# Batched truncated-Fourier filtering, mode mixing and Gaussian-blurred inverse transform

A Trainium2 kernel in raw Bass, and a series of changes to it. Each change is traced through the code, then its result is given.

The sync engine streams eight images through a three-slot ring `x_ring`. For each image the tensor engine forms a truncated Fourier spectrum by matmul in two stages, with vector-engine transposes between them; the scalar engine builds a Tanh-gated filter `kb`, the vector engine multiplies spectrum by filter, and gpsimd blurs the mode sums along the batch into `acc`, except that the vector engine adds the last image's share. After all images, one block of matmuls mixes channels per mode with `w_sb`. A second loop then turns, expands and blurs each image back to rows in PSUM banks, and the scalar and vector engines copy alternate chunks into `rows`, which the sync engine stores. The five instruction streams are ordered only by counting semaphores such as `s1_done`, `parts_done`, `f_done`, `rows_act` and `rows_dve`.

## The inputs

The reference program's inputs, by name, type and shape:

~~~text
x: float32 [8, 32, 128, 128]
L0_conv_conv_w: float32 [72, 32]
L0_conv_bn_gamma: float32 [72]
L0_conv_bn_beta: float32 [72]
L0_conv_bn_mean: float32 [72]
L0_conv_bn_var: float32 [72]
L0_conv_lamb_l: float32 [32]
L0_conv_lamb_h: float32 [32]
L0_conv_inside_all: float32 [32, 1, 1]
L1_conv_w1: float32 [32, 32, 20, 20]
~~~

## The kernel

This version passes the check below.

~~~python
from contextlib import ExitStack
import numpy as np
import concourse.bass as bass
from concourse import mybir
N, C, H = 8, 32, 128
MODES = 20
GROUPS, TAPS = 8, 9
J, Q, S = 4, 3, 2
SQ = S * Q
PLANE = SQ * MODES
HALFP = Q * MODES
HALF = 33
NW = 2 * HALF
NF = MODES + 1
TRIPLES = 12
BPAD = 32
REACH = 4
LOWER = 12
SLOTS = 12
EDGE = SLOTS - 1
LANES = MODES + 1
MAIN = EDGE * LANES
NTAB = MAIN + 9
FILTERS = GROUPS * TAPS
KROWS = 80
FREQ = ([2, 1, 0, 19, 18, 3, 4, 5, 15, 16, 17], [6, 7, 8, 12, 13, 14, 9, 10, 11, None, None])
FORWARD = ((2, -1), (5, 1), (0, 1), (6, 1))
MIRROR = ((2, 1), (10, -1), (5, -1), (8, -1))
DC_SLOT = 2
O_LT = 0
O_RU = O_LT + 2 * 64
O_BT = O_RU + 4 * 64
O_L = O_BT + N * N
O_EYE = O_L + 6 * 64
O_EX = O_EYE + 4 * C
O_TW = O_EX + J * PLANE
O_LH = O_TW + NW
O_TURN = O_LH + 3 * H
NC128 = O_TURN + S * Q * C
P_TAB = 0
P_OWN = 4 * NTAB
P_LH = P_OWN + 3 * C
P_BN = P_LH + 3 * C
NPAR = P_BN + 4
def frequency(s, j, q):
    a = min(Q * j + q, MODES // 2)
    return a if s == 0 else (MODES - a) % MODES
def column(s, b):
    return b if s == 0 else (MODES - b) % MODES
def channel_order():
    return np.array([2 * (g * 8 + t * 4 + i) + e for t in range(2) for g in range(2)
                     for e in range(2) for i in range(4)])
def gaussian():
    k = np.exp(-0.5 * np.arange(-REACH, REACH + 1, dtype=np.float32) ** 2)
    return (k / k.sum()).astype(np.float64)
def blur_matrix(n):
    k = gaussian()
    m = np.zeros((n, n))
    for o in range(n):
        for i in range(2 * REACH + 1):
            m[o, min(max(o + i - REACH, 0), n - 1)] += k[i]
    return m
def constants():
    th = 2 * np.pi / H
    h = np.arange(H)
    edge = np.zeros((2, H))
    edge[0, 1], edge[0, H - 1] = 1, -1
    edge[1, H - 2], edge[1, 0] = 1, -1
    taps = [(di, dj) for di in (-1, 0, 1) for dj in (-1, 0, 1)]
    lt = np.zeros((H, 2, 32))
    for half in range(2):
        for k, a in enumerate(FREQ[half]):
            if a is not None:
                lt[:, 0, half * SLOTS + k] = np.cos(th * a * h)
                lt[:, 1, half * SLOTS + k] = np.sin(th * a * h)
        lt[:, 0, half * SLOTS + EDGE] = edge[half]
    lt = np.tile(lt.reshape(H // 2, 2 * 64), (2, 1))
    ru = np.zeros((2, H, 2, 32))
    for lane in range(LANES):
        c, sn = np.cos(th * (lane % MODES) * h), np.sin(th * (lane % MODES) * h)
        ru[0, :, 0, lane], ru[1, :, 0, lane] = c, -sn
        ru[0, :, 1, lane], ru[1, :, 1, lane] = -sn, -c
    for e in range(2):
        ru[0, :, 0, LANES + e] = edge[e]
        ru[1, :, 1, LANES + e] = edge[e]
    ru = ru.reshape(2, 4, 32, 64).transpose(0, 2, 1, 3).reshape(64, 4 * 64)
    ru = np.tile(ru, (2, 1))
    ls = np.zeros((2, 2, 32, 6, 2, 32 * 2))
    for half in range(2):
        for ri in range(2):
            unit = 1 if ri == 0 else 1j
            for dj in (-1, 0, 1):
                for b in range(MODES):
                    eb = np.exp(1j * th * b)
                    terms = [(b, unit * eb ** dj)]
                    if ri == 0 and dj:
                        terms.append((LANES, 1) if dj < 0 else (LANES + 1, eb))
                    for lane, z in terms:
                        w = z * np.conj(eb)
                        f = (np.real(z), w.imag, -w.real) if half == 0 else (w.imag, np.real(z), -np.imag(z))
                        for k in range(3):
                            ls[half, ri, lane, dj + 1, 0, k * MODES + b] = f[k]
            unit = 1 if ri == 0 else -1j
            for di in (-1, 0, 1):
                for e in range(2):
                    for k0, a in enumerate(FREQ[half]):
                        if a is None:
                            continue
                        ea = np.exp(1j * th * a)
                        z = unit * ea ** di
                        w = z * np.conj(ea)
                        f = (np.real(z), w.imag, -w.real) if e == 0 else (w.imag, np.real(z), -np.imag(z))
                        for k in range(3):
                            ls[half, ri, e * EDGE + k0, 3 + di + 1, 1, k * MODES + a] = f[k]
    lsum = np.stack([ls[..., i, 0 if i < 3 else 1, :] for i in range(6)], -2).reshape(128, 6 * 64)
    eye = np.zeros((2, 2, C, 2, 2, C))
    for half in range(2):
        for sign in range(2):
            eye[half, :, :, half, sign, :] = np.eye(C) * (1 - 2 * sign)
    eye = eye.reshape(128, 4 * C)
    phi = lambda a: np.array([1, np.cos(th * a), np.sin(th * a)])
    ex = np.zeros((128, J, 2, Q, MODES))
    for j in range(J):
        half, (at, step) = j // 2, FORWARD[j]
        for q in range(Q):
            a0 = FREQ[half][at + step * q]
            for b0 in range(MODES):
                for (a, b), sign in (((a0, b0), (1, 1)), (((MODES - a0) % MODES, (MODES - b0) % MODES), (-1, 1))):
                    for k in range(3):
                        for pl in range(2):
                            ex[k * MODES + b, j, pl, q, b0] += sign[pl] * phi(a)[k]
                            ex[64 + k * MODES + a, j, pl, q, b0] += sign[pl] * phi(b)[k]
    ex = ex.reshape(128, J * PLANE)
    tab = np.zeros((KROWS, 2, 2, NTAB))
    for half in range(2):
        for k0, a in enumerate(FREQ[half]):
            if a is None:
                continue
            for lane in range(LANES):
                b = lane % MODES
                ea, eb = np.exp(1j * th * a), np.exp(1j * th * b)
                g = 1 - 1j * np.conj(ea) * np.conj(eb)
                at = k0 * LANES + lane
                for t, (di, dj) in enumerate(taps):
                    z = g * ea ** di * eb ** dj
                    tab[t:FILTERS:TAPS, half, 0, at] = z.real
                    tab[t:FILTERS:TAPS, half, 1, at] = -z.imag
                tab[FILTERS, half, 0, at], tab[FILTERS, half, 1, at] = g.real, -g.imag
                if a == 0 and b == 0:
                    tab[FILTERS + 1, half, 0, at] = 1
        for t, (di, dj) in enumerate(taps):
            if di == (-1, 1)[half]:
                tab[t:FILTERS:TAPS, half, :, MAIN + dj + 1] = 1
            if dj:
                tab[t:FILTERS:TAPS, half, :, MAIN + 3 + (0 if dj < 0 else 3) + di + 1] = 1
    kept = np.concatenate([np.arange(HALF), np.arange(H - HALF, H)])
    tw = np.zeros((2, 2, BPAD, H))
    for b in range(MODES):
        tw[0, 0, b], tw[0, 1, b] = np.cos(th * h * b), -np.sin(th * h * (b + 1))
        tw[1, 0, b], tw[1, 1, b] = -np.sin(th * h * b), -np.cos(th * h * (b + 1))
    rows = blur_matrix(H)
    tw = (tw.reshape(128, H) @ rows.T)[:, kept] * (0.5 / (H * H))
    tw[:, HALF] = 0
    lh = np.zeros((3, 128, H))
    for s in range(3):
        for a in range(MODES + 1):
            lh[s, s * NF + a] = rows @ np.cos(th * h * a)
            lh[s, 64 + s * NF + a] = rows @ np.sin(th * h * a)
    wide = np.zeros((128, NC128), np.float32)
    order = np.arange(C).reshape(C // 2, 2).T.reshape(-1)
    wide[:, O_LT:O_RU] = lt
    wide[:, O_RU:O_BT] = ru
    wide[:, O_BT:O_L] = blur_matrix(N).T.reshape(1, -1)
    wide[:, O_L:O_EYE] = lsum
    wide[:, O_EYE:O_EX] = eye
    wide[:, O_EX:O_TW] = ex
    wide[:, O_TW:O_LH] = tw
    wide[:, O_LH:O_TURN] = lh.reshape(3, 128, H // 2, 2).transpose(1, 0, 3, 2).reshape(128, -1)
    for s in range(S):
        for q in range(Q):
            at = O_TURN + (s * Q + (q if s == 0 else Q - 1 - q)) * C
            wide[q * C:(q + 1) * C, at:at + C] = blur_matrix(C).T[:, order]
    narrow = np.zeros((KROWS, P_LH), np.float32)
    narrow[:, P_TAB:P_OWN] = tab.reshape(KROWS, -1)
    group = channel_order() // (C // GROUPS)
    narrow[:FILTERS, P_OWN:P_OWN + C] = (np.arange(FILTERS) // TAPS)[:, None] == group[None]
    narrow[FILTERS, P_OWN + C:P_OWN + 2 * C] = 1
    narrow[FILTERS + 1, P_OWN + 2 * C:P_LH] = -1
    return wide, narrow
def hartley_conv_kernel(nc, x, wide, narrow, conv_wt, mix_w, out):
    fp32 = mybir.dt.float32
    ALU = mybir.AluOpType
    ACT = mybir.ActivationFunctionType
    HC = C // 2
    RING = 3
    def view(ap, *dims):
        return bass.AP(tensor=ap.tensor, offset=ap.offset, ap=[ap.ap[0], *[list(d) for d in dims]])
    def from_(n, least):
        return not isinstance(n, int) or n >= least
    ctx = ExitStack()
    with ctx:
        def sb(name, shape):
            return ctx.enter_context(nc.sbuf_tensor(name, shape, fp32))
        def sem(name):
            return ctx.enter_context(nc.semaphore(name))
        x_ring = sb("x_ring", [128, RING, HC, 2, H])
        k_wide = sb("k_wide", [128, NC128])
        k_tab = sb("k_tab", [KROWS, NPAR])
        conv_sb = sb("conv_sb", [C, FILTERS])
        w_sb = sb("w_sb", [128, S * Q * MODES, C])
        y_sb = sb("y_sb", [128, 2, 8, 4, 32])
        spec = sb("spec", [128, 2, SLOTS, 32])
        prod = sb("prod", [128, 2, EDGE, LANES])
        edges = sb("edges", [128, 6, 32])
        edges_t = sb("edges_t", [128, 6, C])
        basis = sb("basis", [128, C])
        bn = sb("bn", [KROWS, 6])
        gain = sb("gain", [KROWS, 3, C])
        gmask = sb("gmask", [KROWS, C])
        lf = sb("lf", [96, 1])
        warm = sb("warm", [KROWS, 1])
        kb = sb("kb", [KROWS, C])
        parts = sb("parts", [128, 2, 2, HALFP])
        spread = sb("spread", [128, N, PLANE])
        acc = sb("acc", [128, N, PLANE])
        idle = sb("idle", [128, 256])
        mixin = sb("mixin", [128, HALFP, J, 3, N])
        mixed = sb("mixed", [Q * C, N, S * J, BPAD])
        modes = sb("modes", [128, 2, (C + 2) * NF + 1])
        cols = sb("cols", [128, 2, TRIPLES, NW])
        rows = sb("rows", [128, 2, C // 2, 2, H])
        ps = ctx.enter_context(nc.psum_tensor("ps", [128, 8, 512], fp32))
        tables_in, turn_in, filter_in, sums_in, rest_in = map(
            sem, ("tables_in", "turn_in", "filter_in", "sums_in", "rest_in"))
        weights_in = [sem(f"weights_in{i}") for i in range(2)]
        x_in = [sem(f"x_in{i}") for i in range(2 * RING)]
        idle_ready, cleared = sem("idle_ready"), sem("cleared")
        s1_done, y_out, s2_done, spec_out = map(sem, ("s1_done", "y_out", "s2_done", "spec_out"))
        setup, root_done, logit_done, lf_done, kb_done, coef_done = map(
            sem, ("setup", "root_done", "logit_done", "lf_done", "kb_done", "coef_done"))
        edge_done, edges_out, prod_done, basis_done, basis_out, sums_done, parts_done = map(
            sem, ("edge_done", "edges_out", "prod_done", "basis_done", "basis_out", "sums_done", "parts_done"))
        spread_done, acc_done, last_share = map(sem, ("spread_done", "acc_done", "last_share"))
        zeroed, mixin_dve, mixin_act, mix_done, mixed_act, mixed_dve = map(
            sem, ("zeroed", "mixin_dve", "mixin_act", "mix_done", "mixed_act", "mixed_dve"))
        gaps_zero, turned, modes_act, modes_dve, t_done, cols_act, cols_dve = map(
            sem, ("gaps_zero", "turned", "modes_act", "modes_dve", "t_done", "cols_act", "cols_dve"))
        f_done, rows_act, rows_dve = map(sem, ("f_done", "rows_act", "rows_dve"))
        out_done = [sem(f"out_done{i}") for i in range(2)]
        B_Z, B_COEF, B_SMALL = 4, 6, 7
        AT_LOGIT, AT_BASIS, AT_SUM = 0, 16, 64
        B_T, B_F = 3, (5, 6, 7)
        B_TURN, B_MIX = 1, 5
        def const(offset, *dims):
            return view(k_wide[:, offset:offset + 1], *dims)
        block = ctx.enter_context(nc.Block())
        CHUNKS = [(s, r, 6 if s == 0 else 5) for s in range(3) for r in range(2)]
        PLACED = (1, 1, 2, 2, 3, 3)
        ROUND = 3
        @block.sync
        def _(sp):
            by_pair = x.rearrange("n (i e) (k r) w -> n (e k) i (r w)", e=2, r=2)
            def load(n, g):
                u = n % RING
                if n >= RING:
                    sp.wait_ge(s1_done, 2 * (n - RING) + g + 1)
                sp.dma_start(x_ring[:, u, 8 * g:8 * g + 8, :, :].rearrange("p i r w -> p i (r w)"),
                             by_pair[n, :, 8 * g:8 * g + 8, :]).then_inc(x_in[2 * u + g], 16)
            load(0, 0)
            sp.dma_start(k_wide[:, O_RU:O_BT], wide[:, O_RU:O_BT]).then_inc(turn_in, 16)
            load(0, 1)
            load(1, 0)
            sp.dma_start(k_tab[:, :], narrow).then_inc(filter_in, 16)
            sp.dma_start(conv_sb[:, :], conv_wt).then_inc(filter_in, 16)
            load(1, 1)
            sp.dma_start(k_wide[:, O_BT:O_TW], wide[:, O_BT:O_TW]).then_inc(sums_in, 16)
            load(2, 0)
            load(2, 1)
            part = S * Q * MODES // 2
            for n in range(3, N):
                for g in range(2):
                    load(n, g)
                if n < 5:
                    cut = slice((n - 3) * part, (n - 2) * part)
                    sp.dma_start(w_sb[:, cut, :], mix_w[:, cut, :]).then_inc(weights_in[n - 3], 16)
                if n == 5:
                    sp.dma_start(k_wide[:, O_TW:], wide[:, O_TW:]).then_inc(rest_in, 16)
            to_pair = out.rearrange("n (k g) h w -> n k (g h w)", g=2).rearrange("n k (q e) -> n q k e", e=2 * H)
            def store(n, u):
                for s in range(3):
                    sp.wait_ge(rows_act, n * ROUND + PLACED[2 * s])
                    sp.wait_ge(rows_dve, n * ROUND + PLACED[2 * s])
                    pairs = to_pair[bass.ds(n, 1), :, s:HC:3, :].rearrange("a q k e -> q (a k) e")
                    sp.dma_start(pairs, rows[:, u, s:HC:3, :, :].rearrange("q k r w -> q k (r w)")
                                 ).then_inc(out_done[u], 16)
            for n in range(2):
                store(n, n)
            with sp.Fori(1, N // 2) as it:
                for u in range(2):
                    store(it * 2 + u, u)
            for u in range(2):
                sp.wait_ge(out_done[u], 48 * (N // 2))
        @block.tensor
        def _(pe):
            def keep_busy(count):
                for _ in range(count):
                    nc.tensor.matmul(ps[:, 0, 0:256], idle[:, 0:128], idle[:, :], start=True, stop=True)
            def stage1(n, g):
                u = n % RING
                pe.wait_ge(x_in[2 * u + g], 16 * (n // RING + 1))
                if n > 0:
                    pe.wait_ge(y_out, 2 * (n - 1) + g + 1)
                for r in range(2):
                    for e in range(2):
                        rows_in = slice(64 * e, 64 * e + 64)
                        for t in range(2):
                            last = nc.tensor.matmul(ps[64 * t:64 * t + 64, 2 * g + e, :],
                                                    k_wide[rows_in, O_LT + 64 * r:O_LT + 64 * r + 64],
                                                    x_ring[rows_in, u, 8 * g + 4 * t:8 * g + 4 * t + 4, r, :],
                                                    start=(r == 0), stop=(r == 1))
                last.then_inc(s1_done, 1)
            def stage2(n, g):
                if n == 0 and g == 0:
                    pe.wait_ge(turn_in, 16)
                pe.wait_ge(y_out, 2 * n + g + 1)
                if n > 0 and g == 0:
                    pe.wait_ge(spec_out, n)
                for block_w in range(4):
                    for t in range(2):
                        rows_in = slice(64 * t, 64 * t + 64)
                        for half in range(2):
                            last = nc.tensor.matmul(
                                view(ps[64 * half:64 * half + 64, B_Z + t, 8 * g:8 * g + 1], (1, 8), (16, SLOTS)),
                                k_wide[rows_in, O_RU + 64 * block_w:O_RU + 64 * block_w + 64],
                                y_sb[rows_in, g, :, block_w, half * SLOTS:(half + 1) * SLOTS],
                                start=(block_w == 0), stop=(block_w == 3))
                last.then_inc(s2_done, 1)
            def logits(n):
                if n == 0:
                    pe.wait_ge(filter_in, 32)
                pe.wait_ge(spec_out, n + 1)
                if n > 0:
                    pe.wait_ge(parts_done, n)
                nc.tensor.matmul(ps[0:FILTERS, B_SMALL, AT_LOGIT:AT_LOGIT + 1], conv_sb[:, :],
                                 spec[0:C, n % 2, DC_SLOT, 0:1], start=True, stop=True).then_inc(logit_done, 1)
            def coefficients(n):
                pe.wait_ge(kb_done, n + 1)
                if n > 0:
                    pe.wait_ge(prod_done, n)
                for quad in range(4):
                    last = nc.tensor.matmul(ps[32 * quad:32 * quad + 32, B_COEF, 0:NTAB], kb[:, :],
                                            k_tab[:, P_TAB + quad * NTAB:P_TAB + (quad + 1) * NTAB],
                                            start=True, stop=True)
                last.then_inc(coef_done, 1)
            def edge_sums(n):
                if n == 0:
                    pe.wait_ge(sums_in, 16)
                pe.wait_ge(edges_out, n + 1)
                for k in range(3):
                    for side in range(2):
                        i = 3 * side + k
                        last = nc.tensor.matmul(ps[64 * side:64 * side + 64, B_SMALL, AT_BASIS:AT_BASIS + C],
                                                const(O_L + 64 * i, (1, 64)), edges_t[:, i, :],
                                                start=(k == 0), stop=(k == 2))
                last.then_inc(basis_done, 1)
            def mode_sums(n):
                pe.wait_ge(prod_done, n + 1)
                pe.wait_ge(basis_out, n + 1)
                u = n % 2
                def out_at(j, lo, hi):
                    return ps[32 * j:32 * j + 32, B_SMALL, AT_SUM + lo:AT_SUM + hi]
                def plus_minus(half, sign):
                    return const(O_EYE + (half * 2 + sign) * C, (1, C))
                for j in range(J):
                    at, step = FORWARD[j]
                    nc.tensor.matmul(out_at(j, 0, PLANE), plus_minus(j // 2, 0),
                                     view(prod[:, u, at, 0:1], (0, 2), (step * LANES, Q), (1, MODES)),
                                     start=True, stop=False)
                for pl in range(2):
                    for j in range(J):
                        at, step = MIRROR[j]
                        nc.tensor.matmul(out_at(j, pl * HALFP, (pl + 1) * HALFP), plus_minus(j // 2, 1 - pl),
                                         view(prod[:, u, at, MODES:MODES + 1], (step * LANES, Q), (-1, MODES)),
                                         start=False, stop=False)
                for j in range(J):
                    last = nc.tensor.matmul(out_at(j, 0, PLANE), basis[:, :], const(O_EX + j * PLANE, (1, PLANE)),
                                            start=False, stop=True)
                last.then_inc(sums_done, 1)
            pe.wait_ge(idle_ready, 1)
            keep_busy(6)
            pe.wait_ge(tables_in, 16)
            for n in range(N):
                stage1(n, 0)
                if n > 1:
                    edge_sums(n - 2)
                if n > 0:
                    stage2(n - 1, 1)
                if n > 1:
                    mode_sums(n - 2)
                stage1(n, 1)
                if n > 0:
                    logits(n - 1)
                stage2(n, 0)
                if n > 0:
                    coefficients(n - 1)
            stage2(N - 1, 1)
            edge_sums(N - 2)
            mode_sums(N - 2)
            logits(N - 1)
            keep_busy(2)
            coefficients(N - 1)
            keep_busy(3)
            edge_sums(N - 1)
            mode_sums(N - 1)
            pe.wait_ge(rest_in, 16)
            keep_busy(8)
            for half in weights_in:
                pe.wait_ge(half, 16)
            pe.wait_ge(mixin_dve, 1)
            pe.wait_ge(mixin_act, 1)
            for b in range(MODES):
                for q in range(Q):
                    at = (b % 8) * 2 * J * N
                    for s in range(S):
                        last = nc.tensor.matmul(
                            view(ps[q * C:(q + 1) * C, B_MIX + b // 8, at:at + 1], (1, 2 * J * N)),
                            w_sb[:, (s * Q + q) * MODES + b, :],
                            mixin[:, q * MODES + b, :, 1 - s:3 - s, :], start=(s == 0), stop=(s == 1))
                if b % 8 == 7 or b == MODES - 1:
                    last.then_inc(mix_done, 1)
            def turn(n):
                if from_(n, 1):
                    pe.wait_ge(modes_act, n)
                    pe.wait_ge(modes_dve, n)
                for s in range(S):
                    for j in range(J):
                        here = [q for q in range(Q) if (Q * j + q <= MODES // 2 if s == 0
                                                        else 0 < Q * j + q < MODES // 2)]
                        a = Q * j + here[0] if s == 0 else MODES - (Q * j + here[-1])
                        first = here[0] if s == 0 else Q - 1 - here[-1]
                        size = len(here) * C
                        for quad in range(4):
                            to = a + quad % 2
                            bank, slot = (0, to) if to < LOWER else (1, to - LOWER)
                            last = nc.tensor.matmul(
                                ps[32 * quad:32 * quad + 32, B_TURN + bank, slot * C:slot * C + size],
                                mixed[:, n, s * J + j, :],
                                k_wide[0:Q * C, O_TURN + (s * Q + first) * C:O_TURN + (s * Q + first) * C + size],
                                start=True, stop=True)
                last.then_inc(turned, 1)
            def await_modes(n):
                pe.wait_ge(modes_act, n + 1)
                pe.wait_ge(modes_dve, n + 1)
                if from_(n, 1):
                    pe.wait_ge(cols_act, n)
                    pe.wait_ge(cols_dve, n)
            def to_columns(n, u):
                for t in range(TRIPLES):
                    first = t // 6 * HC + t % 6 * 3
                    for half in (slice(0, 64), slice(64, 128)):
                        last = nc.tensor.matmul(ps[half, B_T + t // 6, (t % 6) * NW:(t % 6 + 1) * NW],
                                                modes[half, u, first * NF:first * NF + 64],
                                                k_wide[half, O_TW:O_TW + NW], start=True, stop=True)
                    if t in (5, TRIPLES - 1):
                        last.then_inc(t_done, 1)
            def to_rows(n, u, part, next_columns=False):
                if part == 0:
                    pe.wait_ge(cols_act, n + 1)
                    pe.wait_ge(cols_dve, n + 1)
                for k in range(3 * part, 3 * part + 3):
                    s, r, nt = CHUNKS[k]
                    if k >= 3:
                        pe.wait_ge(rows_dve if k % 2 == 0 else rows_act, n * ROUND + PLACED[k - 3])
                    elif from_(n, 1):
                        pe.wait_ge(rows_dve if k % 2 == 0 else rows_act, (n - 1) * ROUND + PLACED[k + 3])
                    if k == 2 and next_columns:
                        await_modes(n + 1)
                    for g in range(2):
                        last = nc.tensor.matmul(ps[64 * g:64 * g + 64, B_F[k % 3], 0:nt * NW],
                                                const(O_LH + s * H + r * H // 2, (1, H // 2)),
                                                cols[:, u, 6 * g:6 * g + nt, :], start=True, stop=True)
                    last.then_inc(f_done, 1)
            keep_busy(2)
            pe.wait_ge(gaps_zero, 1)
            pe.wait_ge(mixed_dve, 1)
            pe.wait_ge(mixed_act, 1)
            turn(0)
            keep_busy(2)
            await_modes(0)
            to_columns(0, 0)
            turn(1)
            for n in range(N):
                to_rows(n, n % 2, 0, next_columns=n + 1 < N)
                if n + 1 < N:
                    to_columns(n + 1, (n + 1) % 2)
                if n + 2 < N:
                    turn(n + 2)
                to_rows(n, n % 2, 1)
        def place_modes(copy, bank, u):
            lo, size = (0, LOWER) if bank == 0 else (LOWER, NF - LOWER)
            return copy(view(modes[:, u, lo:lo + 1], (NF, C), (1, size)),
                        view(ps[:, B_TURN + bank, 0:1], (1, C), (C, size)))
        def place_rows(copy, k, u):
            s, r, nt = CHUNKS[k]
            return copy(view(rows[:, u, s, r, 0:1], (3 * 2 * H, nt), (H - HALF, 2), (1, HALF)),
                        view(ps[:, B_F[k % 3], 0:1], (NW, nt), (HALF, 2), (1, HALF)))
        def unmix(copy, bank):
            b0, nb = bank * 8, min(8, MODES - bank * 8)
            copy(view(mixed[:, 0, 0, b0:b0 + 1], (BPAD, J), (S * J * BPAD, N), (1, nb)),
                 view(ps[0:Q * C, B_MIX + bank, 0:1], (2 * N, J), (1, N), (2 * J * N, nb)))
            skip = 0
            if bank == 0:
                skip = 1
                copy(view(mixed[:, 0, J, 0:1], (BPAD, J), (S * J * BPAD, N)),
                     view(ps[0:Q * C, B_MIX, N:N + 1], (2 * N, J), (1, N)))
            first, at = MODES - b0 - skip, N + skip * 2 * J * N
            return copy(view(mixed[:, 0, J, first:first + 1], (BPAD, J), (S * J * BPAD, N), (-1, nb - skip)),
                        view(ps[0:Q * C, B_MIX + bank, at:at + 1], (2 * N, J), (1, N), (2 * J * N, nb - skip)))
        def place_parts(copy, j):
            part = slice(C * j, C * j + C)
            return copy(view(mixin[part, 0, j, 0, 0:1], (N, 2), (J * 3 * N, Q * MODES), (1, N)),
                        view(acc[part, 0, 0:1], (Q * MODES, 2), (1, Q * MODES), (PLANE, N)))
        def place_minus_odd(j):
            part = slice(C * j, C * j + C)
            return nc.scalar.mul(view(mixin[part, 0, j, 2, 0:1], (J * 3 * N, Q * MODES), (1, N)),
                                 view(acc[part, 0, 0:1], (1, Q * MODES), (PLANE, N)), -1.0)
        @block.scalar
        def _(act):
            act.dma_start(k_wide[:, O_LT:O_RU], wide[:, O_LT:O_RU]).then_inc(tables_in, 16)
            def filters(n):
                act.wait_ge(logit_done, n + 1)
                nc.scalar.activation(lf[0:FILTERS, :], ps[0:FILTERS, B_SMALL, AT_LOGIT:AT_LOGIT + 1], ACT.Tanh,
                                     bias=bn[0:FILTERS, 5:6], scale=bn[0:FILTERS, 4:5]).then_inc(lf_done, 1)
                act.wait_ge(lf_done, n + 1)
                if n > 0:
                    act.wait_ge(coef_done, n)
                nc.scalar.mul(kb[:, :], gmask[:, :], lf[0:KROWS, :]).then_inc(kb_done, 1)
            def keep_basis(n):
                act.wait_ge(basis_done, n + 1)
                if n > 0:
                    act.wait_ge(sums_done, n)
                nc.scalar.copy(basis[:, :], ps[:, B_SMALL, AT_BASIS:AT_BASIS + C]).then_inc(basis_out, 1)
            def keep_parts(n):
                act.wait_ge(sums_done, n + 1)
                if n > 1:
                    act.wait_ge(acc_done, n - 1)
                nc.scalar.copy(view(parts[:, n % 2, 0, 0:1], (1, PLANE)),
                               ps[:, B_SMALL, AT_SUM:AT_SUM + PLANE]).then_inc(parts_done, 1)
            act.wait_ge(setup, 1)
            nc.scalar.activation(bn[:, 1:2], bn[:, 0:1], ACT.Sqrt).then_inc(root_done, 1)
            act.wait_ge(root_done, 1)
            nc.scalar.activation(warm[:, :], bn[:, 1:2], ACT.Tanh)
            act.wait_ge(setup, 4)
            for n in range(N):
                if n > 0:
                    keep_basis(n - 1)
                    keep_parts(n - 1)
                filters(n)
            keep_basis(N - 1)
            keep_parts(N - 1)
            act.wait_ge(last_share, 1)
            act.wait_ge(zeroed, 2)
            for j in range(J):
                last = place_minus_odd(j)
            last.then_inc(mixin_act, 1)
            act.wait_ge(mix_done, 1)
            unmix(nc.scalar.copy, 0)
            act.wait_ge(mix_done, 3)
            unmix(nc.scalar.copy, 2).then_inc(mixed_act, 1)
            def modes_step(n, u):
                act.wait_ge(turned, n + 1)
                if from_(n, 2):
                    act.wait_ge(t_done, n * 2 - 2)
                place_modes(nc.scalar.copy, 0, u).then_inc(modes_act, 1)
            def cols_step(n, u):
                act.wait_ge(t_done, n * 2 + 1)
                nc.scalar.copy(cols[:, u, 0:6, :], ps[:, B_T, 0:6 * NW]).then_inc(cols_act, 1)
            def rows_step(n, u, it, chunks):
                if from_(it, 1) and chunks[0] < 3:
                    act.wait_ge(out_done[u], it * 48)
                for k in chunks:
                    act.wait_ge(f_done, n * 6 + k + 1)
                    place_rows(nc.scalar.copy, k, u).then_inc(
                        rows_act, 1)
            def write_step(n, u, it):
                rows_step(n, u, it, (0, 2))
                cols_step(n + 1, 1 - u)
                modes_step(n + 2, u)
                rows_step(n, u, it, (4,))
            modes_step(0, 0)
            cols_step(0, 0)
            modes_step(1, 1)
            for n in (0, 1):
                write_step(n, n, 0)
            with act.Fori(1, N // 2 - 1) as it:
                for u in range(2):
                    write_step(it * 2 + u, u, it)
            rows_step(N - 2, 0, N // 2 - 1, (0, 2))
            cols_step(N - 1, 1)
            rows_step(N - 2, 0, N // 2 - 1, (4,))
            rows_step(N - 1, 1, N // 2 - 1, (0, 2, 4))
        @block.vector
        def _(dve):
            tt = nc.vector.tensor_tensor
            nc.vector.memset(idle[:, :], 0.5).then_inc(idle_ready, 1)
            nc.vector.memset(lf[:, :], 1.0)
            nc.vector.memset(edges[:, :, :], 0.0).then_inc(cleared, 1)
            def turn_rows(n, g):
                dve.wait_ge(s1_done, 2 * n + g + 1)
                if n > 0:
                    dve.wait_ge(s2_done, 2 * (n - 1) + g + 1)
                nc.vector.transpose(view(y_sb[:, g, 0, 0, 0:1], (1, 1024)),
                                    view(ps[:, 2 * g, 0:1], (1, 1024))).then_inc(y_out, 1)
            def turn_columns(n):
                dve.wait_ge(s2_done, 2 * n + 2)
                if n > 1:
                    dve.wait_ge(prod_done, n - 1)
                nc.vector.transpose(view(spec[:, n % 2, 0, 0:1], (1, SLOTS * 32)),
                                    view(ps[:, B_Z, 0:1], (16, SLOTS), (512, 2), (1, 16))).then_inc(spec_out, 1)
            def products(n):
                u = n % 2
                dve.wait_ge(coef_done, n + 1)
                dve.wait_ge(spec_out, n + 1)
                if n > 0:
                    dve.wait_ge(edges_out, n)
                else:
                    dve.wait_ge(cleared, 1)
                tt(edges[:, 0:3, 0:LANES + 2], view(spec[:, u, EDGE, 0:1], (0, 3), (1, LANES + 2)),
                   view(ps[:, B_COEF, MAIN:MAIN + 1], (1, 3), (0, LANES + 2)), ALU.mult)
                tt(view(edges[:, 3, 0:1], (32, 3), (EDGE, 2), (1, EDGE)),
                   view(spec[:, u, 0, LANES:LANES + 1], (0, 3), (1, 2), (32, EDGE)),
                   view(ps[:, B_COEF, MAIN + 3:MAIN + 4], (1, 3), (3, 2), (0, EDGE)), ALU.mult).then_inc(edge_done, 1)
                dve.wait_ge(edge_done, n + 1)
                if n > 0:
                    dve.wait_ge(basis_done, n)
                nc.vector.transpose(view(edges_t[:, 0, 0:1], (1, 6 * 32)),
                                    view(edges[:, 0, 0:1], (1, 6 * 32))).then_inc(edges_out, 1)
                if n > 1:
                    dve.wait_ge(sums_done, n - 1)
                tt(prod[:, u, :, :], spec[:, u, 0:EDGE, 0:LANES],
                   view(ps[:, B_COEF, 0:1], (LANES, EDGE), (1, LANES)), ALU.mult).then_inc(prod_done, 1)
            turn_rows(0, 0)
            turn_rows(0, 1)
            dve.wait_ge(filter_in, 32)
            def bn_at(i):
                return k_tab[:, P_BN + i:P_BN + i + 1]
            def row_of(i):
                return k_tab[:, P_LH + i * C:P_LH + (i + 1) * C]
            def own(i):
                return k_tab[:, P_OWN + i * C:P_OWN + (i + 1) * C]
            nc.vector.tensor_scalar(bn[:, 0:1], bn_at(3), 1e-5, None, ALU.add).then_inc(setup, 1)
            nc.vector.scalar_tensor_tensor(gain[:, 0, :], row_of(2), 1.0, row_of(0), op0=ALU.add, op1=ALU.mult)
            tt(gain[:, 1, :], row_of(2), row_of(0), ALU.mult)
            nc.vector.scalar_tensor_tensor(gain[:, 2, :], row_of(1), 1.0, own(1), op0=ALU.add,
                                           op1=ALU.mult).then_inc(setup, 1)
            dve.wait_ge(setup, 2)
            tt(gain[:, 0, :], gain[:, 0, :], own(0), ALU.mult)
            tt(gain[:, 1, :], gain[:, 1, :], own(2), ALU.mult)
            dve.wait_ge(root_done, 1)
            nc.vector.reciprocal(bn[:, 2:3], bn[:, 1:2]).then_inc(setup, 1)
            dve.wait_ge(setup, 3)
            tt(bn[:, 3:4], bn[:, 2:3], bn_at(0), ALU.mult)
            tt(gmask[:, :], gain[:, 0, :], gain[:, 1, :], ALU.add).then_inc(cleared, 1)
            dve.wait_ge(cleared, 2)
            tt(gmask[:, :], gmask[:, :], gain[:, 2, :], ALU.add)
            nc.vector.tensor_scalar(bn[:, 4:5], bn[:, 3:4], 1.0 / (H * H), None, ALU.mult)
            tt(bn[:, 0:1], bn[:, 3:4], bn_at(2), ALU.mult).then_inc(cleared, 1)
            dve.wait_ge(cleared, 3)
            tt(bn[:, 5:6], bn_at(1), bn[:, 0:1], ALU.subtract).then_inc(setup, 1)
            for n in range(1, N):
                turn_rows(n, 0)
                turn_columns(n - 1)
                turn_rows(n, 1)
                products(n - 1)
            turn_columns(N - 1)
            products(N - 1)
            dve.wait_ge(acc_done, N - 1)
            dve.wait_ge(parts_done, N)
            share = blur_matrix(N)[:, N - 1]
            for k in np.flatnonzero(share):
                last = nc.vector.scalar_tensor_tensor(
                    acc[:, int(k), :], view(parts[:, 1, 0, 0:1], (1, PLANE)), float(share[k]), acc[:, int(k), :],
                    op0=ALU.mult, op1=ALU.add)
            last.then_inc(last_share, 1)
            dve.wait_ge(last_share, 1)
            dve.wait_ge(zeroed, 2)
            for j in range(J):
                last = place_parts(nc.vector.tensor_copy, j)
            last.then_inc(mixin_dve, 1)
            for quad in range(4):
                bank, slot = (1, NF - 1 - LOWER) if quad % 2 == 0 else (0, 0)
                last = nc.vector.memset(ps[32 * quad:32 * quad + 32, B_TURN + bank, slot * C:slot * C + C], 0.0)
            last.then_inc(gaps_zero, 1)
            dve.wait_ge(mix_done, 2)
            unmix(nc.vector.tensor_copy, 1).then_inc(mixed_dve, 1)
            def modes_step(n, u):
                dve.wait_ge(turned, n + 1)
                if from_(n, 2):
                    dve.wait_ge(t_done, n * 2 - 2)
                place_modes(nc.vector.tensor_copy, 1, u).then_inc(modes_dve, 1)
            def cols_step(n, u):
                dve.wait_ge(t_done, n * 2 + 2)
                nc.vector.tensor_copy(cols[:, u, 6:TRIPLES, :],
                                      ps[:, B_T + 1, 0:(TRIPLES - 6) * NW]).then_inc(cols_dve, 1)
            def rows_step(n, u, it, chunks):
                if from_(it, 1) and chunks[0] < 3:
                    dve.wait_ge(out_done[u], it * 48)
                for k in chunks:
                    dve.wait_ge(f_done, n * 6 + k + 1)
                    place_rows(nc.vector.tensor_copy, k, u).then_inc(
                        rows_dve, 1)
            def write_step(n, u, it):
                rows_step(n, u, it, (1,))
                cols_step(n + 1, 1 - u)
                modes_step(n + 2, u)
                rows_step(n, u, it, (3, 5))
            modes_step(0, 0)
            cols_step(0, 0)
            modes_step(1, 1)
            for n in (0, 1):
                write_step(n, n, 0)
            with dve.Fori(1, N // 2 - 1) as it:
                for u in range(2):
                    write_step(it * 2 + u, u, it)
            rows_step(N - 2, 0, N // 2 - 1, (1,))
            cols_step(N - 1, 1)
            rows_step(N - 2, 0, N // 2 - 1, (3, 5))
            rows_step(N - 1, 1, N // 2 - 1, (1, 3, 5))
        @block.gpsimd
        def _(pool):
            tt = nc.gpsimd.tensor_tensor
            nc.gpsimd.memset(mixin[:, :, :, :, :], 0.0)
            nc.gpsimd.memset(mixed[:, :, :, :], 0.0).then_inc(zeroed, 1)
            nc.gpsimd.memset(modes[:, :, :], 0.0)
            nc.gpsimd.memset(rows[:, :, :, :, :], 0.0).then_inc(zeroed, 1)
            pool.wait_ge(sums_in, 16)
            def spread_step(n):
                pool.wait_ge(parts_done, n + 1)
                lo = max(n - REACH, 0)
                src = view(parts[:, n % 2, 0, 0:1], (0, N - lo), (1, PLANE))
                weight = const(O_BT + n * N + lo, (1, N - lo), (0, PLANE))
                if n == 0:
                    tt(acc[:, :, :], src, weight, ALU.mult).then_inc(acc_done, 1)
                    return
                pool.wait_ge(acc_done, n)
                tt(spread[:, lo:, :], src, weight, ALU.mult).then_inc(spread_done, 1)
                pool.wait_ge(spread_done, n)
                tt(acc[:, lo:, :], acc[:, lo:, :], spread[:, lo:, :], ALU.add).then_inc(acc_done, 1)
            for n in range(N - 1):
                spread_step(n)
def kernel(**inputs):
    import concourse.bacc as bacc
    from concourse.bass_utils import run_bass_kernel_spmd
    wide, narrow = constants()
    order = channel_order()
    w1 = np.asarray(inputs["L1_conv_w1"])[order]
    a_at = np.array([[[frequency(s, j, q) for q in range(Q)] for s in range(S)] for j in range(J)])
    b_at = np.array([[column(s, b) for b in range(MODES)] for s in range(S)])
    mix_w = w1[:, :, a_at[:, :, :, None], b_at[None, :, None, :]]
    mix_w = mix_w.transpose(2, 0, 3, 4, 5, 1).reshape(J * C, S * Q * MODES, C)
    mix_w = np.ascontiguousarray(mix_w)
    def per_channel(a):
        return np.broadcast_to(np.asarray(a).reshape(C)[order], (KROWS, C))
    def per_filter(a):
        a = np.asarray(a).reshape(FILTERS, 1)
        return np.concatenate([a, a[:KROWS - FILTERS]], 0)
    narrow = np.concatenate(
        [narrow] + [per_channel(inputs[f"L0_conv_{k}"]) for k in ("lamb_l", "lamb_h", "inside_all")]
        + [per_filter(inputs[f"L0_conv_bn_{k}"]) for k in ("gamma", "beta", "mean", "var")], 1)
    arrays = {
        "x": np.ascontiguousarray(inputs["x"]),
        "wide": wide,
        "narrow": np.ascontiguousarray(narrow, dtype=np.float32),
        "conv_wt": np.ascontiguousarray(np.asarray(inputs["L0_conv_conv_w"]).T[order]),
        "mix_w": mix_w,
    }
    nc = bacc.Bacc("TRN2", target_bir_lowering=False, num_devices=1)
    args = [nc.dram_tensor(k, a.shape, mybir.dt.from_np(a.dtype), kind="ExternalInput").ap()
            for k, a in arrays.items()]
    out = nc.dram_tensor("out", (N, C, H, H), mybir.dt.float32, kind="ExternalOutput").ap()
    hartley_conv_kernel(nc, *args, out)
    result = run_bass_kernel_spmd(nc, [arrays], core_ids=[0])
    return result.results[0]["out"]
~~~

## The check

Each version is built for the chip and then run in the instruction-level simulator with its race detector on. The run must end, and the outputs must be finite and agree with the reference within bounds. A version can fail by a data race (a PSUM bank conflict among them), a semaphore race, a deadlock, NaN or inf, wrong values, a read of memory that it has not written, or a refusal by the build. The simulator fills memory that was never written with NaN and refuses most reads of bytes that still belong to an earlier tile.

## Change 1, to the kernel above

~~~diff
--- before.py
+++ after.py
@@ -490,7 +490,10 @@
             to_columns(0, 0)
             turn(1)
             for n in range(N):
-                to_rows(n, n % 2, 0, next_columns=n + 1 < N)
+                to_rows(n, n % 2, 0)
+                if n + 1 < N:
+                    await_modes(n + 1)
+                to_rows(n, n % 2, 1)
                 if n + 1 < N:
                     to_columns(n + 1, (n + 1) % 2)
                 if n + 2 < N:
~~~

The change takes await_modes(n + 1) out of the first to_rows call and adds a to_rows(n, n % 2, 1) call before to_columns, with the call after turn kept. Two things are to be checked: whether f_done rises per image by the six that rows_step counts on, and whether each B_F bank is rewritten only after place_rows has read it.

Each `to_rows` call covers three chunks, and each chunk ends in `last.then_inc(f_done, 1)`. Image 0 now gets part 0, part 1 and part 1 again, so `f_done` rises by nine and chunks 3, 4 and 5 are written twice. `rows_step` waits for `n * 6 + k + 1`, so chunk 4 of image 0 is released at 5, by its first copy.

Chunk 4 lies in `B_F[4 % 3]`, bank 6. The scalar engine places it after `modes_step(2, 0)`, which waits for `turned` at 3. On the tensor engine `turn(2)` raises that count, and the second `to_rows(0, 0, 1)` follows. Its chunk 4 waits only for `rows_dve` at `PLACED[1]` = 1, met since chunk 1 was placed; nothing ahead of that write waits for `rows_act` at 3.

The repeated write and the scalar read of bank 6 are therefore unordered on the same partitions, a collision under the Trainium skill's "PSUM — Partial Sum Buffer", although the sums are equal. Banks 5 and 7 are equally open to the vector engine. The `f_done` miscount acts in image 1, after chunk 4 on the scalar queue.

Verdict: it fails with a data race.

Result: the version failed with a data race.

~~~text
PsumBankConflict: PSUM bank conflict (core 0): Activation READ(ps) and the earlier PE WRITE(ps) both use PSUM bank 6, partitions 0-31, and nothing orders them: the earlier instruction is PE instruction #902 and engine Activation is only synchronized with PE instructions through #899. Two engines may not access one 2048-byte PSUM bank within the same 32-partition quadrant at the same time, reads included and whether or not their bytes overlap (here partitions 0-63 on PE and 0-127 on Activation): the bank is one single-ported RAM per partition and the hardware does not arbitrate. On trn2 the NEFF runs to completion and NRT reports TRAINIUM_NC_ERROR_TYPE_PSUM_COLLISION (NRT_EXEC_COMPLETED_WITH_ERR, code 1004), a colliding read can return corrupted data and a colliding Activation or DVE write is mostly dropped; measured for every pairing of a PE write, an Activation read or write and a DVE read or write in one block, clean across quadrants and across banks. Order the two with a semaphore wait, or put them on different banks. (neuron-cc's scheduler fences such pairs, in a pass concourse does not run; Tile serializes the accesses to each PSUM bank.)
[cut]
~~~

## Change 2, to the kernel above

~~~diff
--- before.py
+++ after.py
@@ -22,7 +22,7 @@
 MAIN = EDGE * LANES
 NTAB = MAIN + 9
 FILTERS = GROUPS * TAPS
-KROWS = 80
+KROWS = FILTERS + 2
 FREQ = ([2, 1, 0, 19, 18, 3, 4, 5, 15, 16, 17], [6, 7, 8, 12, 13, 14, 9, 10, 11, None, None])
 FORWARD = ((2, -1), (5, 1), (0, 1), (6, 1))
 MIRROR = ((2, 1), (10, -1), (5, -1), (8, -1))
@@ -218,7 +218,6 @@
         gain = sb("gain", [KROWS, 3, C])
         gmask = sb("gmask", [KROWS, C])
         lf = sb("lf", [96, 1])
-        warm = sb("warm", [KROWS, 1])
         kb = sb("kb", [KROWS, C])
         parts = sb("parts", [128, 2, 2, HALFP])
         spread = sb("spread", [128, N, PLANE])
@@ -249,13 +248,12 @@
         out_done = [sem(f"out_done{i}") for i in range(2)]
         B_Z, B_COEF, B_SMALL = 4, 6, 7
         AT_LOGIT, AT_BASIS, AT_SUM = 0, 16, 64
-        B_T, B_F = 3, (5, 6, 7)
+        B_T, B_F = 3, ((0, 5), (6, 7))
         B_TURN, B_MIX = 1, 5
         def const(offset, *dims):
             return view(k_wide[:, offset:offset + 1], *dims)
         block = ctx.enter_context(nc.Block())
         CHUNKS = [(s, r, 6 if s == 0 else 5) for s in range(3) for r in range(2)]
-        PLACED = (1, 1, 2, 2, 3, 3)
         ROUND = 3
         @block.sync
         def _(sp):
@@ -288,8 +286,8 @@
             to_pair = out.rearrange("n (k g) h w -> n k (g h w)", g=2).rearrange("n k (q e) -> n q k e", e=2 * H)
             def store(n, u):
                 for s in range(3):
-                    sp.wait_ge(rows_act, n * ROUND + PLACED[2 * s])
-                    sp.wait_ge(rows_dve, n * ROUND + PLACED[2 * s])
+                    sp.wait_ge(rows_act, n * ROUND + s + 1)
+                    sp.wait_ge(rows_dve, n * ROUND + s + 1)
                     pairs = to_pair[bass.ds(n, 1), :, s:HC:3, :].rearrange("a q k e -> q (a k) e")
                     sp.dma_start(pairs, rows[:, u, s:HC:3, :, :].rearrange("q k r w -> q k (r w)")
                                  ).then_inc(out_done[u], 16)
@@ -463,23 +461,26 @@
                                                 k_wide[half, O_TW:O_TW + NW], start=True, stop=True)
                     if t in (5, TRIPLES - 1):
                         last.then_inc(t_done, 1)
-            def to_rows(n, u, part, next_columns=False):
-                if part == 0:
+            def to_rows(n, u, s):
+                pair = n * ROUND + s
+                if s == 0:
                     pe.wait_ge(cols_act, n + 1)
                     pe.wait_ge(cols_dve, n + 1)
-                for k in range(3 * part, 3 * part + 3):
-                    s, r, nt = CHUNKS[k]
-                    if k >= 3:
-                        pe.wait_ge(rows_dve if k % 2 == 0 else rows_act, n * ROUND + PLACED[k - 3])
-                    elif from_(n, 1):
-                        pe.wait_ge(rows_dve if k % 2 == 0 else rows_act, (n - 1) * ROUND + PLACED[k + 3])
-                    if k == 2 and next_columns:
-                        await_modes(n + 1)
+                if pair >= 2:
+                    pe.wait_ge(rows_act, pair - 1)
+                    pe.wait_ge(rows_dve, pair - 1)
+                nt = CHUNKS[2 * s][2]
+                banks = B_F[(u + s) % 2]
+                for step in range(2):
                     for g in range(2):
-                        last = nc.tensor.matmul(ps[64 * g:64 * g + 64, B_F[k % 3], 0:nt * NW],
-                                                const(O_LH + s * H + r * H // 2, (1, H // 2)),
-                                                cols[:, u, 6 * g:6 * g + nt, :], start=True, stop=True)
-                    last.then_inc(f_done, 1)
+                        for r in range(2):
+                            at = 64 * (step ^ r)
+                            last = nc.tensor.matmul(ps[64 * g:64 * g + 64, banks[r], 0:nt * NW],
+                                                    k_wide[at:at + 64, O_LH + s * H + r * 64:O_LH + s * H + r * 64 + 64],
+                                                    cols[at:at + 64, u, 6 * g:6 * g + nt, :],
+                                                    start=(step == 0), stop=(step == 1))
+                            if step == 1 and g == 1:
+                                last.then_inc(f_done, 1)
             keep_busy(2)
             pe.wait_ge(gaps_zero, 1)
             pe.wait_ge(mixed_dve, 1)
@@ -490,12 +491,15 @@
             to_columns(0, 0)
             turn(1)
             for n in range(N):
-                to_rows(n, n % 2, 0, next_columns=n + 1 < N)
+                to_rows(n, n % 2, 0)
+                if n + 1 < N:
+                    await_modes(n + 1)
+                to_rows(n, n % 2, 1)
                 if n + 1 < N:
                     to_columns(n + 1, (n + 1) % 2)
                 if n + 2 < N:
                     turn(n + 2)
-                to_rows(n, n % 2, 1)
+                to_rows(n, n % 2, 2)
         def place_modes(copy, bank, u):
             lo, size = (0, LOWER) if bank == 0 else (LOWER, NF - LOWER)
             return copy(view(modes[:, u, lo:lo + 1], (NF, C), (1, size)),
@@ -503,7 +507,7 @@
         def place_rows(copy, k, u):
             s, r, nt = CHUNKS[k]
             return copy(view(rows[:, u, s, r, 0:1], (3 * 2 * H, nt), (H - HALF, 2), (1, HALF)),
-                        view(ps[:, B_F[k % 3], 0:1], (NW, nt), (HALF, 2), (1, HALF)))
+                        view(ps[:, B_F[(u + s) % 2][r], 0:1], (NW, nt), (HALF, 2), (1, HALF)))
         def unmix(copy, bank):
             b0, nb = bank * 8, min(8, MODES - bank * 8)
             copy(view(mixed[:, 0, 0, b0:b0 + 1], (BPAD, J), (S * J * BPAD, N), (1, nb)),
@@ -548,8 +552,6 @@
                                ps[:, B_SMALL, AT_SUM:AT_SUM + PLANE]).then_inc(parts_done, 1)
             act.wait_ge(setup, 1)
             nc.scalar.activation(bn[:, 1:2], bn[:, 0:1], ACT.Sqrt).then_inc(root_done, 1)
-            act.wait_ge(root_done, 1)
-            nc.scalar.activation(warm[:, :], bn[:, 1:2], ACT.Tanh)
             act.wait_ge(setup, 4)
             for n in range(N):
                 if n > 0:
~~~

The change sets KROWS to FILTERS + 2, drops the warm activation, and makes to_rows accumulate two 64-row halves into alternating bank pairs, one row group per call. Two things are to be checked: whether rows_act and rows_dve at pair - 1 show that the pair's banks have been read, and whether both halves are summed in a bank before its f_done increment.

The scalar engine places chunks 0, 2, 4 and the vector engine chunks 1, 3, 5, so each counter rises once per row group. After the group numbered `pair` = 3n + s is read, both stand at `pair + 1`. The bank index `(u + s) % 2` has the parity of `pair`, so a group reuses the banks of `pair - 2`, whose reads bring both counters to `pair - 1`. That is the awaited value, and this place holds.

In `to_rows(0, 0, 0)` the banks are (0, 5). Step 0 with g = 0, r = 0 takes operands from partitions 0-63 and writes `ps[0:64, 0, 0:396]`. Step 1 with the same g and r has `at` = 64, takes partitions 64-127, and adds into the same 396 columns. Three matmuls stand between them and none carries a wait.

Operands at partitions 0 and 64 are different row tiles, which the array runs concurrently. The Trainium skill's "PSUM — Partial Sum Buffer" leaves ordering such writes to one bank and quadrant to software, and reports a collision from four columns up. The two halves race in bank 0 before `f_done` rises. The `KROWS` and `warm` edits play no part.

Verdict: it fails with a data race.

Result: the version failed with a data race.

~~~text
PsumBankConflict: PSUM bank conflict (core 0): PE WRITE(ps) and the earlier PE WRITE(ps) both use PSUM bank 0, partitions 0-31, and nothing orders them: the earlier instruction is PE instruction #832 and engine PE is only synchronized with PE instructions through #799. PSUM collision: two Tensor Engine matmuls from different row tiles (stationary operands at SBUF partitions 0 and 64, tiling mode 64x64) write the same PSUM bank quadrant (partitions 0-63 and 0-63) without ordering. The PE array runs different row tiles of one tiling mode concurrently; on trn2 this is NRT error 1004 (PSUM_COLLISION) at 4 or more fp32 columns per matmul and silently wrong sums at 1-2 columns. Order the two with a semaphore wait, or put them on different banks. (neuron-cc's scheduler fences such pairs, in a pass concourse does not run; Tile serializes the accesses to each PSUM bank.)
[cut]
~~~

## Change 3, to the kernel above

~~~diff
--- before.py
+++ after.py
@@ -22,7 +22,7 @@
 MAIN = EDGE * LANES
 NTAB = MAIN + 9
 FILTERS = GROUPS * TAPS
-KROWS = 80
+KROWS = FILTERS + 2
 FREQ = ([2, 1, 0, 19, 18, 3, 4, 5, 15, 16, 17], [6, 7, 8, 12, 13, 14, 9, 10, 11, None, None])
 FORWARD = ((2, -1), (5, 1), (0, 1), (6, 1))
 MIRROR = ((2, 1), (10, -1), (5, -1), (8, -1))
@@ -67,6 +67,7 @@
     edge[0, 1], edge[0, H - 1] = 1, -1
     edge[1, H - 2], edge[1, 0] = 1, -1
     taps = [(di, dj) for di in (-1, 0, 1) for dj in (-1, 0, 1)]
+    lt = np.zeros((H, 2, 2, 16))
     lt = np.zeros((H, 2, 32))
     for half in range(2):
         for k, a in enumerate(FREQ[half]):
@@ -97,6 +98,8 @@
                         terms.append((LANES, 1) if dj < 0 else (LANES + 1, eb))
                     for lane, z in terms:
                         w = z * np.conj(eb)
+                        f = ((z.real if dj or lane < LANES else 0, w.imag, -w.real) if half == 0
+                             else (w.imag, np.real(z), -np.imag(z)))
                         f = (np.real(z), w.imag, -w.real) if half == 0 else (w.imag, np.real(z), -np.imag(z))
                         for k in range(3):
                             ls[half, ri, lane, dj + 1, 0, k * MODES + b] = f[k]
@@ -218,7 +221,6 @@
         gain = sb("gain", [KROWS, 3, C])
         gmask = sb("gmask", [KROWS, C])
         lf = sb("lf", [96, 1])
-        warm = sb("warm", [KROWS, 1])
         kb = sb("kb", [KROWS, C])
         parts = sb("parts", [128, 2, 2, HALFP])
         spread = sb("spread", [128, N, PLANE])
@@ -548,14 +550,12 @@
                                ps[:, B_SMALL, AT_SUM:AT_SUM + PLANE]).then_inc(parts_done, 1)
             act.wait_ge(setup, 1)
             nc.scalar.activation(bn[:, 1:2], bn[:, 0:1], ACT.Sqrt).then_inc(root_done, 1)
-            act.wait_ge(root_done, 1)
-            nc.scalar.activation(warm[:, :], bn[:, 1:2], ACT.Tanh)
             act.wait_ge(setup, 4)
             for n in range(N):
+                filters(n)
                 if n > 0:
                     keep_basis(n - 1)
                     keep_parts(n - 1)
-                filters(n)
             keep_basis(N - 1)
             keep_parts(N - 1)
             act.wait_ge(last_share, 1)
~~~

The change sets KROWS to FILTERS + 2, drops the warm activation, adds two overwritten assignments in constants, and puts filters(n) ahead of keep_basis(n - 1) and keep_parts(n - 1). Two things are to be checked: whether the narrower tables keep every row that coefficients contracts, and whether logit_done can reach n + 1 before keep_parts(n - 1) has raised parts_done.

`constants` fills `tab` and the three own masks only in rows 0-71, row `FILTERS` = 72 and row `FILTERS + 1` = 73. With `KROWS` at 74, `kb` and `k_tab` keep all of them; rows 74-79 held zeros in the table and in `gmask`. The added `lt` and `f` values are overwritten by the next assignment. This place holds.

On the scalar queue pass n = 1 now begins with `filters(1)`, whose `act.wait_ge(logit_done, n + 1)` needs 2. `logits(0)` has raised it to 1. The tensor engine issues `logits(1)` in its pass n = 2, behind `mode_sums(0)` of that pass. `mode_sums(0)` waits for `basis_out` at 1, and only `keep_basis(0)` raises it, which now stands behind `filters(1)`.

So `basis_out` stays 0, the tensor engine stops in `mode_sums(0)`, `logits(1)` is never issued, `logit_done` stays 1, and `filters(1)` never passes. `logits(1)` would also need `parts_done` at 1, from `keep_parts(0)` behind the same wait. The vector engine then waits for `s1_done` at 6 from `stage1(2, 1)`, gpsimd for `parts_done` at 1, and every engine is parked.

Verdict: it deadlocks.

Result: the version deadlocked.

~~~text
DeadlockException: Deadlock detected!
simulate(): machine quiescent with 42 timeline(s) still parked — deadlock:
  core 0 I-1699: parked on SemWait { wait: SyncWait { sync_type: semaphore, id: 121, ant_name: Some("logit_done"), wait_mode: sem_ge_imm, wait_value: Some(2), wait_reg: None }, receive_overhead_ns: 8 }
  core 0 I-1701: parked on DeviceAcquire { device: Engine { engine: Activation, component: WAIT_STAGE }, role: OTHER, parts: DeviceParts { mask: 65535, mode: 0 } }
  core 0 I-1958: parked on SemWait { wait: SyncWait { sync_type: semaphore, id: 115, ant_name: Some("s1_done"), wait_mode: sem_ge_imm, wait_value: Some(6), wait_reg: None }, receive_overhead_ns: 11 }
[cut]
~~~

## Change 4, to the kernel above

~~~diff
--- before.py
+++ after.py
@@ -22,7 +22,7 @@
 MAIN = EDGE * LANES
 NTAB = MAIN + 9
 FILTERS = GROUPS * TAPS
-KROWS = 80
+KROWS = FILTERS + 2
 FREQ = ([2, 1, 0, 19, 18, 3, 4, 5, 15, 16, 17], [6, 7, 8, 12, 13, 14, 9, 10, 11, None, None])
 FORWARD = ((2, -1), (5, 1), (0, 1), (6, 1))
 MIRROR = ((2, 1), (10, -1), (5, -1), (8, -1))
@@ -67,6 +67,7 @@
     edge[0, 1], edge[0, H - 1] = 1, -1
     edge[1, H - 2], edge[1, 0] = 1, -1
     taps = [(di, dj) for di in (-1, 0, 1) for dj in (-1, 0, 1)]
+    lt = np.zeros((H, 2, 2, 16))
     lt = np.zeros((H, 2, 32))
     for half in range(2):
         for k, a in enumerate(FREQ[half]):
@@ -97,6 +98,8 @@
                         terms.append((LANES, 1) if dj < 0 else (LANES + 1, eb))
                     for lane, z in terms:
                         w = z * np.conj(eb)
+                        f = ((z.real if dj or lane < LANES else 0, w.imag, -w.real) if half == 0
+                             else (w.imag, np.real(z), -np.imag(z)))
                         f = (np.real(z), w.imag, -w.real) if half == 0 else (w.imag, np.real(z), -np.imag(z))
                         for k in range(3):
                             ls[half, ri, lane, dj + 1, 0, k * MODES + b] = f[k]
@@ -218,7 +221,6 @@
         gain = sb("gain", [KROWS, 3, C])
         gmask = sb("gmask", [KROWS, C])
         lf = sb("lf", [96, 1])
-        warm = sb("warm", [KROWS, 1])
         kb = sb("kb", [KROWS, C])
         parts = sb("parts", [128, 2, 2, HALFP])
         spread = sb("spread", [128, N, PLANE])
@@ -548,10 +550,9 @@
                                ps[:, B_SMALL, AT_SUM:AT_SUM + PLANE]).then_inc(parts_done, 1)
             act.wait_ge(setup, 1)
             nc.scalar.activation(bn[:, 1:2], bn[:, 0:1], ACT.Sqrt).then_inc(root_done, 1)
-            act.wait_ge(root_done, 1)
-            nc.scalar.activation(warm[:, :], bn[:, 1:2], ACT.Tanh)
             act.wait_ge(setup, 4)
             for n in range(N):
+                filters(n)
                 if n > 0:
                     keep_basis(n - 1)
                     keep_parts(n - 1)
~~~

The change sets KROWS to FILTERS + 2, drops the warm activation, adds two overwritten assignments in constants, and adds filters(n) at the loop's top while keeping the later call. Two things are to be checked: whether logits(n) can raise logit_done before keep_parts(n - 1) raises parts_done, and whether kb_done and lf_done rise by the count per image that their waits assume.

On the tensor queue `logits(1)` follows `mode_sums(0)`, which waits for `basis_out` at 1, and itself waits for `parts_done` at 1. `keep_basis(0)` and `keep_parts(0)` raise these, but both stand behind the new `filters(1)`, which waits for `logit_done` at 2. That is a circle in scalar pass n = 1. Pass n = 0 comes first on that queue.

At n = 0 the two keep calls are skipped and `filters(0)` runs twice in a row, so `lf_done` and `kb_done` each rise by two while every wait counts one per image. The first call ends with `nc.scalar.mul(kb[:, :], gmask[:, :], lf[0:KROWS, :])`, which reads `lf`. The second call waits for `logit_done` at 1, already met, and its Tanh writes `lf[0:72]`.

The mul raises `kb_done`, and no wait of the scalar engine ahead of that Tanh, direct or through another engine, covers the mul, so the write of `lf` is not ordered behind the read and the race detector stops there. The second write of `kb` and the circle come later on the queue. The second Tanh produces the same number, so this overlap alone would not change a value.

Verdict: it fails with a data race.

Result: the version failed with a data race.

~~~text
RaceCondition: Single-core race (core 0)
WRITE(lf) without proper synchronization with prior op READ(lf) which is Activation instruction #4, but this WRITE is only synchronized with Activation instructions through #3.
Prior Instruction I-1697 : ACT Activation wait:S[lf_done]>=1 out=[dt.float32@kb_set:[[32, 74], [1, 32]]] in=[dt.float32@gmask_set:[[32, 74], [1, 32]], 0, dt.float32@lf_set:[[1, 74], [1, 1]], 0] func=ActivationFunctionType.Identity  update:S[kb_done]++1
Current Instruction I-1699 : ACT Activation wait:S[logit_done]>=1 out=[dt.float32@lf_set:[[1, 72], [1, 1]]] in=[dt.float32@ps_set+3584:[[4096, 72], [1, 1]], dt.float32@bn_set+5:[[6, 72], [1, 1]], dt.float32@bn_set+4:[[6, 72], [1, 1]], 0] func=ActivationFunctionType.Tanh  update:S[lf_done]++1
~~~

## Change 5, to the kernel above

~~~diff
--- before.py
+++ after.py
@@ -218,7 +218,6 @@
         gain = sb("gain", [KROWS, 3, C])
         gmask = sb("gmask", [KROWS, C])
         lf = sb("lf", [96, 1])
-        warm = sb("warm", [KROWS, 1])
         kb = sb("kb", [KROWS, C])
         parts = sb("parts", [128, 2, 2, HALFP])
         spread = sb("spread", [128, N, PLANE])
@@ -548,8 +547,6 @@
                                ps[:, B_SMALL, AT_SUM:AT_SUM + PLANE]).then_inc(parts_done, 1)
             act.wait_ge(setup, 1)
             nc.scalar.activation(bn[:, 1:2], bn[:, 0:1], ACT.Sqrt).then_inc(root_done, 1)
-            act.wait_ge(root_done, 1)
-            nc.scalar.activation(warm[:, :], bn[:, 1:2], ACT.Tanh)
             act.wait_ge(setup, 4)
             for n in range(N):
                 if n > 0:
~~~

The change removes the warm buffer, the Tanh activation that wrote it, and the scalar engine's wait on root_done before that activation. Two things are to be checked: whether root_done still orders the Sqrt result in bn before the vector engine's reciprocal, and whether the Tanh in filters still finds its bias and scale in bn complete after the wait on setup.

The Sqrt that fills `bn[:, 1:2]` keeps its `.then_inc(root_done, 1)`. The vector engine runs `dve.wait_ge(root_done, 1)` before `nc.vector.reciprocal(bn[:, 2:3], bn[:, 1:2])`, and it rewrites `bn[:, 0:1]`, the Sqrt's input, only later in its stream. The removed scalar wait guarded one read of `bn[:, 1:2]`, that of the removed Tanh; no remaining scalar instruction reads that column. Producer and consumer are still joined by the count of 1.

The Tanh in `filters` takes `bn[0:FILTERS, 5:6]` and `bn[0:FILTERS, 4:5]`. `setup` rises four times: at the `bn[:, 0:1]` sum, at `gain[:, 2, :]`, at the reciprocal, and at the subtraction into `bn[:, 5:6]`. The scale in `bn[:, 4:5]` is written ahead of the instruction that brings `cleared` to 3, and `dve.wait_ge(cleared, 3)` stands before that subtraction. The vector queue is strict FIFO by the Trainium skill's "PSUM — Partial Sum Buffer". `act.wait_ge(setup, 4)` therefore covers both operands, and `gmask` too, before the first `filters` call. `warm` itself had no reader.

Verdict: it passes the check.

Result: the version passed the check.

## Change 6, to the kernel above

~~~diff
--- before.py
+++ after.py
@@ -249,7 +249,7 @@
         out_done = [sem(f"out_done{i}") for i in range(2)]
         B_Z, B_COEF, B_SMALL = 4, 6, 7
         AT_LOGIT, AT_BASIS, AT_SUM = 0, 16, 64
-        B_T, B_F = 3, (5, 6, 7)
+        B_T, B_F = 3, (0, 5, 6, 7)
         B_TURN, B_MIX = 1, 5
         def const(offset, *dims):
             return view(k_wide[:, offset:offset + 1], *dims)
~~~

The change puts bank 0 at the front of the B_F tuple, which then has four entries, while to_rows and place_rows still index it with k % 3. Two things are to be checked: whether bank 0 has no other pending reader or writer while to_rows uses it, and whether the rows_act and rows_dve waits match the distance at which each bank is reused.

Indexed by `k % 3`, the four-entry tuple gives banks 0, 5 and 6; entry 3, bank 7, is never selected, and `to_rows` and `place_rows` share the index. Bank 0 was written by `stage1` and `keep_busy`. Its last outside read is `turn_rows(7, 0)`, which raises `y_out` to 15, and `stage2(7, 0)` waits for 15 before any `to_rows`. The `keep_busy` writes are tensor matmuls ahead in the same queue, where matmuls complete in program order. The output loop otherwise uses banks 1-2 for `turn` and 3-4 for `to_columns`, so bank 0 has no other user. Banks 5 and 6 were read by `unmix`, and every `to_rows` stands behind the waits on `mixed_act` and `mixed_dve`.

The bank sequence still repeats every three chunks. Chunk k from 3 up waits for the reader of chunk k - 3: the vector engine for even k, the scalar engine for odd k, at `n * ROUND + PLACED[k - 3]`. Chunks 0-2 of later images wait for chunk k + 3 of the image before. Each engine's three increments per image match the `PLACED` entries 1, 2, 3, so every rewrite follows the read of its bank.

Verdict: it passes the check.

Result: the version passed the check.

## Change 7, on top of change 5

~~~diff
--- before.py
+++ after.py
@@ -218,6 +218,7 @@
         gain = sb("gain", [KROWS, 3, C])
         gmask = sb("gmask", [KROWS, C])
         lf = sb("lf", [96, 1])
+        warm = sb("warm", [KROWS, 1])
         kb = sb("kb", [KROWS, C])
         parts = sb("parts", [128, 2, 2, HALFP])
         spread = sb("spread", [128, N, PLANE])
@@ -549,6 +550,7 @@
             nc.scalar.activation(bn[:, 1:2], bn[:, 0:1], ACT.Sqrt).then_inc(root_done, 1)
             act.wait_ge(setup, 4)
             for n in range(N):
+                filters(n)
                 if n > 0:
                     keep_basis(n - 1)
                     keep_parts(n - 1)
~~~

The change declares the warm buffer again without a use and adds a filters(n) call at the top of the scalar loop, keeping the later one. Two things are to be checked: whether kb is rewritten only after coefficients has read it for the image concerned, and whether logits(n) can raise logit_done before keep_parts(n - 1) has raised parts_done.

At n = 0 the line `if n > 0:` skips the `coef_done` wait, and two `filters(0)` calls stand in a row, so `kb` is written twice. `coefficients(0)` is released by `kb_done` at 1 from the first mul, so the second write of `kb` is not ordered behind that read.

In pass n = 1 the top `filters(1)` needs `logit_done` at 2. `logits(1)` follows `mode_sums(0)` on the tensor queue, which needs `basis_out` at 1 from `keep_basis(0)`, standing behind `filters(1)`: a circle.

Both faults lie behind an earlier instruction. The first `filters(0)` reads `lf[0:80]` in `nc.scalar.mul(kb[:, :], gmask[:, :], lf[0:KROWS, :])`. The second then waits for `logit_done` at 1, already reached, and its Tanh writes `lf[0:72]`. No wait ahead of that Tanh on the scalar stream covers the completion of that mul, whose only signal is `kb_done`, so the write of `lf` races the read. The Tanh has the same inputs and result, so this overlap alone would not change a value; the check refuses it. The declared `warm` enters no instruction.

Verdict: it fails with a data race.

Result: the version failed with a data race.

~~~text
RaceCondition: Single-core race (core 0)
WRITE(lf) without proper synchronization with prior op READ(lf) which is Activation instruction #4, but this WRITE is only synchronized with Activation instructions through #3.
Prior Instruction I-1697 : ACT Activation wait:S[lf_done]>=1 out=[dt.float32@kb_set:[[32, 80], [1, 32]]] in=[dt.float32@gmask_set:[[32, 80], [1, 32]], 0, dt.float32@lf_set:[[1, 80], [1, 1]], 0] func=ActivationFunctionType.Identity  update:S[kb_done]++1
Current Instruction I-1699 : ACT Activation wait:S[logit_done]>=1 out=[dt.float32@lf_set:[[1, 72], [1, 1]]] in=[dt.float32@ps_set+3584:[[4096, 72], [1, 1]], dt.float32@bn_set+5:[[6, 72], [1, 1]], dt.float32@bn_set+4:[[6, 72], [1, 1]], 0] func=ActivationFunctionType.Tanh  update:S[lf_done]++1
~~~

## Change 8, on top of change 5

~~~diff
--- before.py
+++ after.py
@@ -22,7 +22,7 @@
 MAIN = EDGE * LANES
 NTAB = MAIN + 9
 FILTERS = GROUPS * TAPS
-KROWS = 80
+KROWS = FILTERS + 2
 FREQ = ([2, 1, 0, 19, 18, 3, 4, 5, 15, 16, 17], [6, 7, 8, 12, 13, 14, 9, 10, 11, None, None])
 FORWARD = ((2, -1), (5, 1), (0, 1), (6, 1))
 MIRROR = ((2, 1), (10, -1), (5, -1), (8, -1))
@@ -218,6 +218,7 @@
         gain = sb("gain", [KROWS, 3, C])
         gmask = sb("gmask", [KROWS, C])
         lf = sb("lf", [96, 1])
+        warm = sb("warm", [KROWS, 1])
         kb = sb("kb", [KROWS, C])
         parts = sb("parts", [128, 2, 2, HALFP])
         spread = sb("spread", [128, N, PLANE])
~~~

The change sets KROWS to FILTERS + 2 instead of 80 and declares the warm buffer again without a use. Two things are to be checked: whether rows FILTERS and FILTERS + 1 of narrow, gmask and kb carry all the non-filter terms that coefficients contracts, and whether no instruction reads warm, which nothing writes.

In `constants` row `FILTERS` = 72 of `tab` holds g, and row 73 holds a 1 only at the zero frequency, in lanes 0 and 20. The own masks put 1 in block 1 of row 72 and -1 in block 2 of row 73. On the chip `gmask` is the sum of `gain` 0, 1 and 2, masked by `own(0)` in rows 0-71, `own(2)` in row 73 and `own(1)` in row 72. With `KROWS` = 74 these are all the rows. Rows 74-79 were zero in `tab` and in every mask, so `coefficients` loses only zero products. `lf` has 96 rows set to 1.0, the Tanh overwrites 0-71, and the mul reads 0-73, so rows 72 and 73 of `kb` are `gmask` times 1.0.

On the host `per_filter` appends `a[:KROWS - FILTERS]`, two rows, and `per_channel` broadcasts to 74, so the joined `narrow` matches `k_tab` in height.

`warm` appears once, in `warm = sb("warm", [KROWS, 1])`. The version it starts from has no activation that writes or reads it, and this diff adds none. The buffer takes one float per partition and its fill is never read.

Verdict: it passes the check.

Result: the version passed the check.
